# A change to a kernel

A Trainium2 kernel in Tile. Each change is traced through the code before it is run; then its result is given, and at the end why.

## The inputs

From the reference program:

~~~python
kernel_name = 'mk_prb_d1_jaxref_r4_92c536'
~~~

The reference program's inputs, by name, type and shape:

~~~text
L0_attn_x: float32 [4, 1024, 256]
L0_attn_W_qkv: float32 [256, 768]
L0_attn_b_qkv: float32 [768]
L0_attn_W_out: float32 [256, 256]
L0_attn_b_out: float32 [256]
L0_ffn_w_gate: float32 [16, 256]
L0_ffn_w1_e: float32 [16, 128, 256]
L0_ffn_w3_e: float32 [16, 128, 256]
L0_ffn_w2_e: float32 [16, 256, 128]
L0_ffn_w1_s: float32 [256, 256]
L0_ffn_w3_s: float32 [256, 256]
L0_ffn_w2_s: float32 [256, 256]
~~~

## The kernel

This version passes the check below. Parts that the changes do not touch are left out, as marked.

~~~python
from contextlib import ExitStack
import concourse.bass as bass
import concourse.tile as tile
from concourse import mybir
from concourse.masks import make_identity
from concourse._compat import with_exitstack
F32 = mybir.dt.float32
I32 = mybir.dt.int32
AF = mybir.ActivationFunctionType
ALU = mybir.AluOpType
AX = mybir.AxisListType
PSUM = bass.MemoryType.PSUM
P = 128
B, T, C = 4, 1024, 256
H, DH = 16, 16
NC_ = C // P
TT = T // P
NT = B * TT
NG = H // 4
E, F = 16, 128
FS = 256
G, EG = 4, 4
TOPK_G, TOPK = 2, 4
VS = DH + 1
VW = H * VS + 16
HALF = 512
QT = 4
SL = 256
R = SL // P
PAIRS = (NT * P * TOPK // P + E - 1 + R - 1) // R
TILES = PAIRS * R
SLOTS = TILES * P
WE = 2 * NC_ * F + C
STEPS = B * NG * 2 * TT
PROJECT = 29
ROUTE_FROM = 9
PUT_FROM = 33
TILES_FROM = 98
SHARED_FROM = 10
SHARED_FIRST = 9
RELOAD_AT = 110
GET_AHEAD = 3
FILL_FROM, FILLS = 9, 8
FFN_AHEAD = 3
# ... lines 45 to 63 left out
):
    nc = tc.nc
    xf = x.rearrange("b t c -> (b t) c")
    outf = out.rearrange("b t c -> (b t) c")
    keep = ctx.enter_context(tc.tile_pool(name="keep", bufs=1))
    dram = ctx.enter_context(tc.tile_pool(name="dram", bufs=1, space=bass.MemoryType.DRAM))
    banks = ctx.enter_context(tc.tile_pool(name="banks", bufs=8, space=PSUM))
    k = Kit(tc, banks)
    k.ident = keep.tile([P, P], F32, name="ident")
    make_identity(nc, k.ident)
    power = keep.tile([P, QT], F32, name="power")
    nc.gpsimd.memset(power, -0.5)
    k.slot_i = keep.tile([P, NT, TOPK], I32, name="slot_i")
    k.wk = keep.tile([P, NT, TOPK], F32, name="wk")
    k.tile_e = keep.tile([P, TILES], I32, name="tile_e")
    wqkv_sb = keep.tile([P, NC_, 3 * C + E], F32, name="wqkv_sb")
    bqk_sb = keep.tile([P, 2 * C], F32, name="bqk_sb")
    bv_sb = keep.tile([P, NC_], F32, name="bv_sb")
    wout_sb = keep.tile([P, NC_, C], F32, name="wout_sb")
    cos_sb = keep.tile([P, TT, DH], F32, name="cos_sb")
    sin_sb = keep.tile([P, TT, DH], F32, name="sin_sb")
    k.bo_sb = keep.tile([P, C], F32, name="bo_sb")
    k.w1s_sb = keep.tile([P, NC_, FS], F32, name="w1s_sb")
    k.w3s_sb = keep.tile([P, NC_, FS], F32, name="w3s_sb")
    k.w2s_sb = keep.tile([P, FS // P, C], F32, name="w2s_sb")
    k.xnd = dram.tile([NT * P, C], F32, name="xnd")
    k.xnTd = dram.tile([B, P, NC_, T], F32, name="xnTd")
    k.xs = dram.tile([SLOTS, C], F32, name="xs")
    k.ys = dram.tile([SLOTS, C], F32, name="ys")
    k.we = dram.tile([E * P, WE], F32, name="we")
    k.acc = dram.tile([NT * P, C], F32, name="acc")
    k.xf, k.outf = xf, outf
    att = Attention(ctx, k, wqkv_sb, bqk_sb, bv_sb, wout_sb, cos_sb, sin_sb)
    k.xnTp = ctx.enter_context(tc.tile_pool(name="xnTp", bufs=2))
    xnT = {}
    rt = tc.tile_pool(name="rt", bufs=1, side="right")
    rt_pool = rt.__enter__()
    logits = rt_pool.tile([P, NT, E], F32, name="logits", tag="logits")
    ff = ctx.enter_context(tc.tile_pool(name="ff", bufs=2))
# ... lines 103 to 106 left out
    wg2 = keep.tile([P, NC_, 2, E], F32, name="wg2")
# ... lines 108 to 119 left out
    att.xnT = xnT = norm.xnT
# ... lines 121 to 152 left out
    def weights():
        nc.scalar.dma_start(out=k.w1s_sb, in_=w1s.rearrange("(c p) f -> p c f", p=P))
        nc.scalar.dma_start(out=k.w3s_sb, in_=w3s.rearrange("(c p) f -> p c f", p=P))
        nc.scalar.dma_start(out=k.w2s_sb, in_=w2s.rearrange("(c p) h -> p c h", p=P))
        k.sp(wout_sb, w_out.rearrange("(c p) f -> p c f", p=P))
    def fill(n):
        if n == 0:
            k.zero = ff.tile([P, QT, C], F32, name="zero", tag="st")
            nc.gpsimd.memset(k.zero, 0.0)
        i0, i1 = n * PAIRS // FILLS, (n + 1) * PAIRS // FILLS
        ins = nc.scalar.dma_start(
            out=k.xs[i0 * SL : i1 * SL, :].rearrange("(i p r) c -> p i (r c)", p=P, r=R),
            in_=k.zero[:, :R, :].rearrange("p r c -> p (r c)").unsqueeze(1).to_broadcast(
                [P, i1 - i0, R * C]
            ),
        )
        tc.keep_in_program_order(ins)
# ... lines 170 to 173 left out
    def line_up(n):
        if n < 2 * NC_:
            i, c = divmod(n, NC_)
            w = (w1, w3)[i][c * P : (c + 1) * P, :].rearrange("p (e f) -> p e f", f=F)
            to = of_e[:, :, n * F : (n + 1) * F]
        else:
            w = w2.rearrange("p (e f) -> p e f", f=C)
            to = of_e[:, :, 2 * NC_ * F :]
        nc.scalar.dma_start(out=to, in_=w)
# ... lines 183 to 191 left out
    tiles, ex = None, None
# ... lines 193 to 197 left out
        n, first = done["shared"], SHARED_FIRST * len(shared) // (NT * P // SL)
# ... lines 199 to 215 left out
                done["tiles"] = step
        return now
    def ex_pool():
        return tc.tile_pool(name="ex", bufs=2, side="right")
    def advance():
        nonlocal routing
        if routing is not None and next(routing, "end") == "end":
            routing = None
            rt.__exit__(None, None, None)
    ex = ExitStack()
    now = pieces(0)
    for step in range(STEPS):
# ... lines 228 to 232 left out
        bits = []
# ... lines 234 to 238 left out
        if step > done.get("tiles", STEPS):
            if beside.got == 0:
                ex.close()
                beside.rows = att.rows = ctx.enter_context(
                    tc.tile_pool(name="gp", bufs=4, side="right")
# ... lines 244 to 246 left out
        then = pieces(step + 1) if step + 1 < STEPS else []
# ... lines 248 to 251 left out
class Kit:
    def __init__(self, tc, banks):
        self.tc, self.nc, self.banks = tc, tc.nc, banks
        self.last_sp = self.last_exp = None
        self.ranking = self.slots_known = False
        self.summed = self.shared_rows = 0
    def pe(self, ins):
        self.tc.keep_in_program_order(ins)
    def bank(self, shape, name):
        return self.banks.tile(shape, F32, name=name, tag="b")
    def sp(self, out, in_):
        ins = self.nc.sync.dma_start(out=out, in_=in_)
        self.tc.keep_in_program_order(ins)
        self.last_sp = ins.ins
    def paced(self, ins):
        self.tc.add_manual_dep(
            ins,
            self.pace.name,
            mybir.DependencyInfo(mybir.DependencyClass.Sync, mybir.DependencyReason.DATA),
            reason="pace",
        )
    def rows(self, dram, t, n):
        return dram[t * P : (t + n) * P, :].rearrange("(t p) c -> p t c", p=P)
class Norm:
    def __init__(self, k, att, ff, keep, logits, power):
        self.k, self.nc, self.att, self.ff = k, k.nc, att, ff
        self.logits, self.power = logits, power
        self.gates = {3: (2, 3, 4, 5), 5: (6, 7)}
        self.less = keep.tile([P, NT], F32, name="less")
        self.sq = keep.tile([P, NT], F32, name="sq")
        self.x4, self.xnT, self.part, self.lg = {}, {}, {}, {}
        self.mv, self.rstd, self.off, self.scaled = {}, {}, {}, None
    def load(self, q):
        k, att = self.k, self.att
        if q < 2:
            self.x4[q] = att.one.tile([P, QT, C], F32, name=f"x4_{q}", tag=("oc", "acc")[q])
        elif q < 6:
            of = att.qT if q < 4 else att.kT
            if q % 2 == 0:
                of[1, 0] = att.three.tile(
# ... lines 292 to 294 left out
        else:
            self.x4[q] = self.ff.tile([P, QT, C], F32, name=f"x4_{q}", tag="st")
        k.sp(self.x4[q], k.rows(k.xf, q * QT, QT))
    def stats(self, q):
        nc, ff = self.nc, self.ff
        mv = self.mv[q] = ff.tile([P, QT, 2], F32, name=f"mv_{q}", tag="mv", bufs=5)
        out = []
        for i in range(QT):
            st = ff.tile([P, nc.vector.BN_STATS_DIM], F32, name=f"st_{q}_{i}", tag="bn", bufs=4)
            out.append(lambda i=i, st=st: nc.vector.bn_stats(out=st, in_=self.x4[q][:, i, :]))
            out.append(lambda i=i, st=st: nc.vector.bn_aggr(out=mv[:, i, :], in_=st))
        return out
    def power_of(self, q):
        nc, ff, mv = self.nc, self.ff, self.mv[q]
        rstd = self.rstd[q] = ff.tile([P, QT], F32, name=f"rstd_{q}", tag="rstd", bufs=8)
        keep = self.k.tc.keep_in_program_order
        keep(nc.gpsimd.tensor_scalar_add(mv[:, :, 1], mv[:, :, 1], 1e-5))
        keep(nc.gpsimd.tensor_tensor(rstd, mv[:, :, 1], self.power, ALU.pow))
    def stats_later(self):
        nc, ff = self.nc, self.ff
        other = [
            self.att.pes.tile([P, HALF], F32, name=f"other_{i}", tag="es")[:, j * C : (j + 1) * C]
# ... lines 317 to 321 left out
        def total(q, i):
            n = q * QT + i
            keep(nc.scalar.activation(
                other[n % 2], self.x4[q][:, i, :], AF.Identity, accum_out=self.less[:, n : n + 1]
            ))
        def square(q, i):
            n = q * QT + i
            keep(nc.scalar.activation(
                other[2 + n % 2], self.x4[q][:, i, :], AF.Square,
                bias=self.less[:, n : n + 1], accum_out=self.sq[:, n : n + 1],
            ))
        def mean(q):
            less = self.less[:, q * QT : (q + 1) * QT]
            keep(nc.gpsimd.tensor_scalar_mul(less, less, -1.0 / C))
        def power(q):
            if q < first:
                self.power_of(q)
                off = self.off[q] = ff.tile([P, QT], F32, name=f"off_{q}", tag="off", bufs=6)
# ... lines 340 to 345 left out
            rstd = self.rstd[q] = ff.tile([P, QT], F32, name=f"rstd_{q}", tag="rstd", bufs=8)
            keep(nc.gpsimd.tensor_tensor(rstd, sq, self.power, ALU.pow))
            off = self.off[q] = ff.tile([P, QT], F32, name=f"off_{q}", tag="off", bufs=6)
            keep(nc.gpsimd.tensor_tensor(off, self.less[:, at], rstd, ALU.mult))
        first, last = 5, NT // QT
# ... lines 351 to 360 left out
        return out, on_vector, powers
    def first(self, q):
        nc = self.nc
        for op in self.stats(q):
# ... lines 365 to 375 left out
    def scale(self, q):
        nc = self.nc
        for i in range(QT):
            x = self.x4[q][:, i, :]
            scale = nc.scalar.activation(
                x, x, AF.Identity,
                bias=self.off[q][:, i : i + 1], scale=self.rstd[q][:, i : i + 1],
            )
            if q < 4:
                self.k.tc.keep_in_program_order(scale)
    def store(self, q):
        k = self.k
        k.sp(k.rows(k.xnd, q * QT, QT), self.x4[q])
    def turn(self, q, pair):
        nc, k = self.nc, self.k
        b, hf = divmod(q, 2)
        if hf == 0 and pair == 0 and b < 2:
            self.xnT[b] = k.xnTp.tile([P, NC_, T], F32, name=f"xnT_{b}", tag="xnT")
        if pair == 0:
            if b < 2:
                self.part[q] = self.xnT[b][:, :, hf * HALF : (hf + 1) * HALF]
            else:
                self.part[q] = self.att.one.tile(
                    [P, NC_, HALF], F32, name=f"xnTq_{q}", tag=("oc", "acc")[hf]
                )
        pt = k.bank([P, NC_, 2, P], f"pt_{q}_{pair}")
# ... lines 402 to 412 left out
    def gate(self, qs):
        nc, k = self.nc, self.k
        ps = k.bank([P, HALF], f"pg_{qs[0]}")
# ... lines 416 to 425 left out
        lg = self.ff.tile([P, R, C], F32, name=f"lg_{qs[0]}", tag="y", bufs=3)
# ... lines 427 to 430 left out
        ps = k.bank([P, QT, 4, 32], f"plg_{qs[0]}")
# ... lines 432 to 444 left out
    def moves(self, step):
        k = self.k
        q = step + 3
        if q < NT // QT:
            with k.tc.issue_after(k.last_exp or k.pace):
                self.scale(q)
        if step + 2 < NT // QT:
            self.store(step + 2)
        if 4 <= step + 1 < NT // QT:
            b, hf = divmod(step + 1, 2)
            k.sp(k.xnTd[b][:, :, hf * HALF : (hf + 1) * HALF], self.part[step + 1])
    def pieces(self, step, own):
        out = []
        if step + 2 < NT // QT:
            out += [lambda: self.turn(step + 2, 0), lambda: self.turn(step + 2, 1)]
        if own:
            out.append(own.pop(0))
        if step in self.gates:
            out.append(lambda: self.gate(self.gates[step]))
        if step - 1 in self.gates:
            out.append(lambda: self.logits_of(self.gates[step - 1]))
        return out + own
def route(k, one, logits, tensor):
# ... lines 468 to 471 left out
    def tile_(shape, name, tag=None, bufs=None):
        return one.tile(shape, F32, name=name, tag=tag or name, bufs=bufs)
    with k.tc.issue_after(k.rotary):
        before = tile_([P, P], "before")
# ... lines 476 to 482 left out
        step_i = one.tile([P, ns], I32, name="step_i")
# ... lines 484 to 486 left out
        tile_i = one.tile([P, TILES], I32, name="tile_i")
# ... lines 488 to 526 left out
    def rank(dst, vals, m, tag, eng):
        for d in range(1, m):
            ge = tile_([P, NT, m - d], f"ge_{tag}_{d}", tag="ge", bufs=2)
            nc.vector.tensor_tensor(ge, vals[:, :, : m - d], vals[:, :, d:], ALU.is_ge)
            eng.tensor_tensor(dst[:, :, d:], dst[:, :, d:], ge, ALU.add)
            eng.tensor_tensor(dst[:, :, : m - d], dst[:, :, : m - d], ge, ALU.subtract)
            yield
# ... lines 534 to 540 left out
    def each(a):
        return a.rearrange("p t g -> p (t g)").unsqueeze(2).to_broadcast([P, n, EG])
# ... lines 543 to 561 left out
    def by_tile():
        ps = k.bank([P, nb, P], "per_ps")
        for b in range(nb):
            k.pe(
                nc.tensor.matmul(
                    ps[:, b, :], lhsT=flat[:, b * P : (b + 1) * P], rhs=ones, start=True, stop=True
                )
            )
        nc.scalar.copy(per, ps)
        tensor.append(add_up)
    def add_up():
        ps = k.bank([P, NT, E], "ahead")
# ... lines 574 to 599 left out
        ahead.append(slot)
    tensor.append(by_tile)
    while not ahead:
        yield
    yield
# ... lines 605 to 608 left out
    nc.vector.tensor_tensor(
        more,
        counts.unsqueeze(2).to_broadcast(shape),
        steps.unsqueeze(1).to_broadcast(shape),
        ALU.is_gt,
    )
    yield
    nte = tile_([P, E], "nte")
    nc.vector.tensor_reduce(out=nte, in_=more, axis=AX.X, op=ALU.add)
    yield
    frm = tile_([P, E], "frm")
# ... lines 620 to 626 left out
    yield
    part = tile_([P, E, E], "part", tag="ge", bufs=2)
    nc.vector.tensor_tensor(part, lower, nte.unsqueeze(1).to_broadcast([P, E, E]), ALU.mult)
    yield
    nc.vector.tensor_reduce(out=frm, in_=part, axis=AX.X, op=ALU.add)
    end = tile_([P, E], "end")
    nc.vector.tensor_tensor(end, frm, nte, ALU.add)
    nc.vector.tensor_single_scalar(frm, frm, float(P), op=ALU.mult)
    yield
    nc.vector.tensor_tensor(slot, slot, frm.unsqueeze(1).to_broadcast([P, NT, E]), ALU.add)
    yield
    def take(vals, dst):
        for i in range(TOPK):
            of = tile_([P, NT, E], f"of_{i}", tag="ge", bufs=2)
            nc.vector.scalar_tensor_tensor(of, rk, float(i), vals, ALU.is_equal, ALU.mult)
            yield
            nc.vector.tensor_reduce(out=dst[:, :, i], in_=of, axis=AX.X, op=ALU.add)
            yield
    slot_k = tile_([P, NT, TOPK], "slot_k", tag="allow")
    yield from take(slot, slot_k)
    nc.vector.tensor_copy(k.slot_i, slot_k)
    k.slots_known = True
    yield
    ended = [tile_([P, TILES], f"ended_{i}") for i in range(2)]
    nc.gpsimd.memset(ended[0], 0.0)
    for e in range(E):
        nc.vector.scalar_tensor_tensor(
            ended[(e + 1) % 2], tile_f, end[:, e : e + 1], ended[e % 2], ALU.is_ge, ALU.add
        )
        yield
# ... lines 657 to 661 left out
    wsum = tile_([P, NT], "wsum")
    nc.vector.tensor_reduce(out=wsum, in_=wk, axis=AX.X, op=ALU.add)
    nc.vector.tensor_scalar_add(wsum, wsum, 1e-6)
    yield
    nc.vector.reciprocal(wsum, wsum)
    yield
    nc.vector.tensor_tensor(wk, wk, wsum.unsqueeze(2).to_broadcast([P, NT, TOPK]), ALU.mult)
class Beside:
    def __init__(self, k, xnT, ff):
        self.k, self.nc, self.tc, self.xnT, self.ff = k, k.nc, k.tc, xnT, ff
        self.rows4, self.held, self.later = {}, [], []
        self.got = self.put_next = 0
        self.back = {1}
        self.yg = self.sum = None
    def tick(self):
        due, self.later = self.later, []
        for f in due:
            f()
    def flush(self):
        while self.later or self.held:
            if self.held:
                self.add()
            self.tick()
    def hidden(self, xT, ws, tag):
        nc, k = self.nc, self.k
        ph = k.bank([P, 2, SL], f"ph_{tag}")
        share = SL // len(ws)
        for n in range(2):
            for r, w in enumerate(ws):
                at = slice(r * share, (r + 1) * share)
                for c in range(NC_):
                    k.pe(
                        nc.tensor.matmul(
                            ph[:, n, at], lhsT=w[n][:, c, :], rhs=xT[:, c, at],
                            start=(c == 0), stop=(c == NC_ - 1),
                        )
                    )
        th = self.ff.tile([P, SL], F32, name=f"th_{tag}", tag="th")
        nc.scalar.activation(th, ph[:, 0, :], AF.Tanh, scale=0.5)
        nc.vector.scalar_tensor_tensor(th, th, 1.0, ph[:, 0, :], ALU.add, ALU.mult)
        gu = self.ff.tile([P, SL], F32, name=f"gu_{tag}", tag="gu", bufs=3)
        nc.vector.tensor_tensor(gu, th, ph[:, 1, :], ALU.mult)
        return gu
    def shared_units(self):
        units = []
        for blk in range(NT * P // SL):
            units += self.shared_block(blk)
        return units
    def shared_block(self, blk):
        k, nc = self.k, self.nc
        b, at = divmod(blk * SL, T)
        st = {"gu": []}
        def half(c, n):
            ph = k.bank([P, SL], f"ph_s{blk}_{c}_{n}")
            w = (k.w1s_sb, k.w3s_sb)[n]
            for i in range(NC_):
                k.pe(
                    nc.tensor.matmul(
                        ph, lhsT=w[:, i, c * P : (c + 1) * P],
                        rhs=self.xnT[b][:, i, at : at + SL],
                        start=(i == 0), stop=(i == NC_ - 1),
                    )
                )
            return ph
        def gate(c):
            def run():
                if c == 0:
                    st["x"] = self.ff.tile([P, R, C], F32, name=f"xb_{blk}", tag="y", bufs=3)
                    k.sp(st["x"], k.rows(k.xf, blk * R, R))
                    nc.gpsimd.tensor_tensor(
                        st["x"], st["x"], k.bo_sb.unsqueeze(1).to_broadcast([P, R, C]), ALU.add
                    )
                if at == 0 and c == 0:
                    self.want(b)
                ph = half(c, 0)
                th = st["th"] = self.ff.tile([P, SL], F32, name=f"th_s{blk}_{c}", tag="th")
                nc.scalar.activation(th, ph, AF.Tanh, scale=0.5)
                nc.vector.scalar_tensor_tensor(th, th, 1.0, ph, ALU.add, ALU.mult)
            return run
        def up(c):
            def run():
                ph = half(c, 1)
                gu = self.ff.tile([P, SL], F32, name=f"gu_s{blk}_{c}", tag="gu", bufs=3)
                nc.vector.tensor_tensor(gu, st["th"], ph, ALU.mult)
                st["gu"].append(gu)
            return run
        def last(r):
            def run():
                po = k.bank([P, C], f"pso_{blk}_{r}")
                for c in range(FS // P):
                    k.pe(
                        nc.tensor.matmul(
                            po, lhsT=st["gu"][c][:, r * P : (r + 1) * P], rhs=k.w2s_sb[:, c, :],
                            start=(c == 0), stop=(c == FS // P - 1),
                        )
                    )
                x = st["x"][:, r, :]
                nc.vector.scalar_tensor_tensor(x, po, 0.5, x, ALU.mult, ALU.add)
                if r == R - 1:
                    self.later.append(store)
            return run
        def store():
            k.sp(k.rows(k.acc, blk * R, R), st["x"])
            k.shared_rows = (blk + 1) * R
        return [gate(0), up(0), gate(1), up(1)] + [last(r) for r in range(R)]
    def want(self, b):
        for n in range(1, B):
            if n not in self.back and n <= min(b + 1, B - 2):
                self.reload(n)
    def reload(self, b):
        k = self.k
        self.back.add(b)
        self.xnT[b] = k.xnTp.tile([P, NC_, T], F32, name=f"xnTb_{b}", tag="xnT")
        k.sp(self.xnT[b], k.xnTd[b])
    def fetch(self, q):
        k = self.k
        self.rows4[q] = self.ff.tile([P, QT, C], F32, name=f"rows_{q}", tag="st")
        k.sp(self.rows4[q], k.rows(k.xnd, q * QT, QT))
    def put(self):
        k, nc, tc = self.k, self.nc, self.tc
        i = self.put_next
        self.put_next += 1
        t, kk = divmod(i, TOPK)
        q = t // QT
        if i == 0:
            self.fetch(0)
            self.fetch(1)
        elif i % (QT * TOPK) == 0 and q + 1 < NT // QT:
            self.fetch(q + 1)
        put = nc.gpsimd.indirect_dma_start(
# ... lines 792 to 797 left out
        tc.add_to_no_dep_group("put", put.ins)
        tc.declare_no_dep(put.ins, group="put", reason="rows of their own")
    def expert_units(self, ex):
        k, nc, tc = self.k, self.nc, self.tc
        got, xTs, gus = {}, {}, {}
        def load(i):
            with tc.issue_after(k.last_sp):
                xg = ex.tile([P, R, C], F32, name=f"xg_{i}", tag="xg")
                nc.sync.dma_start(
                    out=xg, in_=k.xs[i * SL : (i + 1) * SL, :].rearrange("(r p) c -> p r c", r=R)
                )
                w = ex.tile([P, R, WE], F32, name=f"w_{i}", tag="w", bufs=3)
                for r in range(R):
                    n = i * R + r
                    e = nc.sync.value_load(k.tile_e[0:1, n : n + 1], min_val=0, max_val=E - 1)
                    last = nc.sync.dma_start(out=w[:, r, :], in_=k.we[bass.ds(e * P, P), :])
            k.last_sp = last.ins
            got[i] = (xg, w)
        def turn(i):
            xg = got[i][0]
            pt = k.bank([P, NC_, R, P], f"ext_{i}")
            for c in range(NC_):
                for r in range(R):
                    k.pe(nc.tensor.transpose(pt[:, c, r, :], xg[:, r, c * P : (c + 1) * P], k.ident))
            xT = self.ff.tile([P, QT, C], F32, name=f"xT_{i}", tag="st")
            xTs[i] = xT[:, :NC_, :]
            nc.scalar.copy(xTs[i], pt.rearrange("p c r n -> p c (r n)"))
        def outer(i):
            py = k.bank([P, R, C], f"exy_{i}")
            for r in range(R):
                k.pe(
                    nc.tensor.matmul(
                        py[:, r, :], lhsT=gus[i][:, r * P : (r + 1) * P],
                        rhs=got[i][1][:, r, 2 * NC_ * F :], start=True, stop=True,
                    )
                )
            y = self.ff.tile([P, R, C], F32, name=f"y_{i}", tag="y", bufs=3)
            nc.scalar.activation(y, py, AF.Copy, scale=0.5)
            self.later.append(
                lambda: k.sp(
                    k.ys[i * SL : (i + 1) * SL, :].rearrange("(r p) c -> p r c", r=R), y
                )
            )
        def gate_and_up(i):
            gu = 2 * NC_ * F
            return [
                got[i][1][:, r, :gu].rearrange("p (n c f) -> n p c f", n=2, c=NC_) for r in range(R)
            ]
        def pair_of(i):
            def run():
                if i == 0:
                    for n in range(FFN_AHEAD - 1):
                        load(n)
                    turn(0)
                if i:
                    outer(i - 1)
                if i + FFN_AHEAD - 1 < PAIRS:
                    load(i + FFN_AHEAD - 1)
                if i + 1 < PAIRS:
                    turn(i + 1)
                gus[i] = self.hidden(xTs[i], gate_and_up(i), f"r{i}")
            return run
        return [pair_of(i) for i in range(PAIRS)] + [lambda: outer(PAIRS - 1)]
    def get(self):
        k, nc, tc = self.k, self.nc, self.tc
        if self.got == NT * TOPK:
            return
        t, kk = divmod(self.got, TOPK)
        self.got += 1
        if kk == 0:
            assert k.shared_rows > t
            self.yg = self.rows.tile([P, TOPK, C], F32, name=f"yg_{t}", tag="yg", bufs=3)
            self.sum = self.rows.tile([P, 1, C], F32, name=f"sum_{t}", tag="sum")
            k.sp(self.sum, k.rows(k.acc, t, 1))
        get = nc.gpsimd.indirect_dma_start(
            out=self.yg[:, kk, :],
# ... lines 874 to 878 left out
        self.held.append((t, kk, self.yg, self.sum))
    def add(self):
        k, nc = self.k, self.nc
        if len(self.held) <= GET_AHEAD and self.got < NT * TOPK:
            return
        if not self.held:
            return
        t, kk, yg, sm = self.held.pop(0)
        nc.vector.scalar_tensor_tensor(
            sm[:, 0, :], yg[:, kk, :], k.wk[:, t, kk : kk + 1], sm[:, 0, :], ALU.mult, ALU.add
        )
        if kk == TOPK - 1:
            to = k.acc if t >= NT - TT else k.outf
            def store():
                k.sp(k.rows(to, t, 1), sm)
                k.summed = t + 1
            self.later.append(store)
class Attention:
    def __init__(self, ctx, k, wqkv_sb, bqk_sb, bv_sb, wout_sb, cos_sb, sin_sb):
        tc = k.tc
        nc = self.nc = k.nc
        self.k = k
        self.wqkv_sb, self.bqk_sb, self.bv_sb, self.wout_sb = wqkv_sb, bqk_sb, bv_sb, wout_sb
        self.cos_sb, self.sin_sb = cos_sb, sin_sb
        one = self.one = ctx.enter_context(tc.tile_pool(name="at1", bufs=1))
        self.two = ctx.enter_context(tc.tile_pool(name="at2", bufs=2))
        self.three = ctx.enter_context(tc.tile_pool(name="at3", bufs=3))
        self.pes = ctx.enter_context(tc.tile_pool(name="at_e", bufs=10))
        self.pads = []
        for i in range(2):
            pad = one.tile([P, 2 * H, 32], F32, name=f"pad_{i}")
            nc.gpsimd.memset(pad, 0.0)
            nc.gpsimd.memset(pad[:, H:, DH : DH + 1], 1.0)
            self.pads.append(pad)
        self.mxs = []
        for i in range(3):
            mx = one.tile([P, 4, 4, 32], F32, name=f"mx_{i}")
            nc.gpsimd.memset(mx, 0.0)
            self.mxs.append(
                (mx[:, :, :, DH : DH + 1], one.tile([P, 4, 4, 1], F32, name=f"mx2_{i}"), mx)
            )
        self.mx_at = 0
        self.qT, self.kT, self.vv, self.q2, self.mx_of, self.o_tok = {}, {}, {}, {}, {}, {}
        self.av, self.accs, self.stores, self.parts = {}, {}, [], []
        self.groups = [(b, g) for b in range(B) for g in range(NG)]
        self.at = 0
        self.late, self.then = [], []
    def product(self, b, t, parts=(0, 1)):
        nc, k = self.nc, self.k
        if parts == (1,):
            self.product_v(b, t)
            return
        if t == 0:
            for gp in range(2):
                if (b, gp) in self.qT:
                    continue
                self.qT[b, gp] = self.three.tile([P, 2, T], F32, name=f"qT_{b}_{gp}", tag="qT")
                self.kT[b, gp] = self.three.tile([P, 2, T], F32, name=f"kT_{b}_{gp}", tag="kT")
            self.vv[b] = self.two.tile([P, TT, VW], F32, name=f"vv_{b}", tag="vv")
            ones = self.vv[b][:, :, : H * VS].rearrange("p t (h d) -> p t h d", d=VS)
            nc.gpsimd.memset(ones[:, :, :, DH:], 1.0)
            nc.gpsimd.memset(self.vv[b][:, :, H * VS :], 1.0)
        pqk = k.bank([P, HALF], f"pqk_{b}_{t}")
        self.weigh(pqk, b, t, 0)
        if 1 in parts:
            pv = k.bank([P, C + E], f"pv_{b}_{t}")
            self.weigh(pv, b, t, HALF)
        if b == 0:
            qk, rot = [
                self.pes.tile([P, HALF], F32, name=f"{n}_{b}_{t}", tag="es").rearrange(
                    "p (h d) -> p h d", d=DH
                )
                for n in ("qk", "rot")
            ]
        else:
            qk, rot = [
                self.two.tile([P, 2 * H, DH], F32, name=f"{n}_{b}_{t}", tag=n, bufs=1)
                for n in ("qk", "rot")
            ]
        k.added = nc.vector.tensor_tensor(
            qk.rearrange("p h d -> p (h d)"), pqk, self.bqk_sb, ALU.add
        ).ins
        self.qk = qk, rot
        if 1 in parts:
            self.keep_v(b, t, pv)
    def weigh(self, ps, b, t, at):
        nc, k = self.nc, self.k
        w = ps.shape[-1]
        for c in range(NC_):
            k.pe(
                nc.tensor.matmul(
                    ps,
                    lhsT=self.xnT[b][:, c, t * P : (t + 1) * P],
                    rhs=self.wqkv_sb[:, c, at : at + w],
                    start=(c == 0),
                    stop=(c == NC_ - 1),
                )
            )
    def product_v(self, b, t):
        pv = self.k.bank([P, C], f"pv_{b}_{t}")
        self.weigh(pv, b, t, HALF)
        self.keep_v(b, t, pv)
    def keep_v(self, b, t, pv):
        nc = self.nc
        nc.scalar.copy(
            self.vv[b][:, t, : H * VS].rearrange("p (h d) -> p h d", d=VS)[:, :, :DH],
            pv[:, :C].rearrange("p (h d) -> p h d", d=DH),
        )
        if b == 0:
            nc.scalar.copy(self.logits[:, t, :], pv[:, C:])
    def rotate(self, b, t):
        nc, (qk, rot) = self.nc, self.qk
        hd = DH // 2
        eng = nc.vector if b == 0 and t % 2 == 0 else nc.gpsimd
        pad = self.pads[t % 2]
        for d0, s0 in ((0, hd), (hd, 0)):
            eng.tensor_tensor(
                rot[:, :, d0 : d0 + hd],
                qk[:, :, s0 : s0 + hd],
                self.sin_sb[:, t, d0 : d0 + hd].unsqueeze(1).to_broadcast([P, 2 * H, hd]),
                ALU.mult,
            )
        eng.tensor_tensor(
            qk, qk, self.cos_sb[:, t, :].unsqueeze(1).to_broadcast([P, 2 * H, DH]), ALU.mult
        )
        self.k.rotary = eng.tensor_tensor(pad[:, :, :DH], qk, rot, ALU.add).ins
    def fold(self):
        nc, k = self.nc, self.k
        ps = k.bank([P, C], "pbv")
        same = self.two.tile([P, NC_, P], F32, name="bv_same", tag="rot", bufs=1)
        nc.gpsimd.tensor_copy(same, self.bv_sb.unsqueeze(2).to_broadcast([P, NC_, P]))
        for c in range(NC_):
            k.pe(
                nc.tensor.matmul(
                    ps, lhsT=same[:, c, :], rhs=self.wout_sb[:, c, :],
                    start=(c == 0), stop=(c == NC_ - 1),
                )
            )
        nc.vector.tensor_tensor(k.bo_sb, k.bo_sb, ps, ALU.add)
    def turn_unit(self, b, t):
        nc, k = self.nc, self.k
        pad = self.pads[t % 2]
        ks = slice(t * P, (t + 1) * P)
        for dst, g0 in ((self.qT, 0), (self.kT, NG)):
            pt = k.bank([P, NG, P], f"ptr_{b}_{t}_{g0}")
            for g in range(NG):
                h = 4 * (g0 + g)
                k.pe(
                    nc.tensor.transpose(
                        pt[:, g, :], pad[:, h : h + 4, :].rearrange("p h d -> p (h d)"), k.ident
                    )
                )
            for gp in range(2):
                copy = nc.scalar.copy(dst[b, gp][:, :, ks], pt[:, 2 * gp : 2 * gp + 2, :])
                if b == 0:
                    k.tc.keep_in_program_order(copy)
    def max_one(self, b, g, s, j):
        nc, k = self.nc, self.k
        qt, hf = divmod(s, 2)
        if (b, g, qt // 4) not in self.mx_of:
            self.mx_of[b, g, qt // 4] = self.mxs[self.mx_at % 3]
            self.mx_at += 1
        ps = k.bank([P, HALF], f"pm_{b}_{g}_{s}_{j}")
        rows = slice(32 * j, 32 * j + 32)
        k.pe(
            nc.tensor.matmul(
                ps,
                lhsT=self.qT[b, g // 2][rows, g % 2, qt * P : (qt + 1) * P],
                rhs=self.kT[b, g // 2][rows, g % 2, hf * HALF : (hf + 1) * HALF],
                start=True,
                stop=True,
            )
        )
        k.pace = nc.vector.tensor_reduce(
            out=self.mx_of[b, g, qt // 4][hf][:, qt % 4, j, :],
            in_=ps,
            axis=AX.X,
            op=ALU.max,
        ).ins
    def max_off(self, b, g, qh):
        nc, k = self.nc, self.k
        first, second, mx = self.mx_of[b, g, qh]
        nc.vector.tensor_tensor(first, first, second, ALU.max)
        ps = k.bank([P, HALF], f"pmt_{b}_{g}_{qh}")
        for i in range(4):
            k.pe(
                nc.tensor.transpose(
                    ps[:, i * P : (i + 1) * P], mx[:, i].rearrange("p j d -> p (j d)"), k.ident
                )
            )
        self.q2[b, g, qh] = self.three.tile([P, HALF], F32, name=f"q2_{b}_{g}_{qh}", tag="q2")
        nc.vector.tensor_tensor(
            self.q2[b, g, qh],
            self.qT[b, g // 2][:, g % 2, qh * HALF : (qh + 1) * HALF],
            ps,
            ALU.subtract,
        )
    def exp_one(self, b, g, s, j):
        nc, k = self.nc, self.k
        qh, kc = divmod(s, TT)
        ps = k.bank([P, HALF], f"ps_{b}_{g}_{s}_{j}")
        rows = slice(32 * j, 32 * j + 32)
        k.pe(
            nc.tensor.matmul(
                ps,
                lhsT=self.kT[b, g // 2][rows, g % 2, kc * P : (kc + 1) * P],
                rhs=self.q2[b, g, qh][rows, :],
                start=True,
                stop=True,
            )
        )
        e = self.pes.tile([P, HALF], F32, name=f"es_{b}_{g}_{s}_{j}", tag="es")
        k.last_exp = nc.scalar.activation(e, ps, AF.Exp, scale=DH**-0.5).ins
        return e
    def av_part(self, half):
        nc, k = self.nc, self.k
        b, g, s, es, part = self.late[0]
        qh, kc = divmod(s, TT)
        if kc == 0 and part == 0:
            self.av[b, g, qh] = k.bank([P, HALF], f"av_{b}_{g}_{qh}")
        av = self.av[b, g, qh]
        cols = slice(0, HALF) if half == 2 else slice(half * SL, (half + 1) * SL)
        for j in range(4):
            h = 4 * g + j
            k.pe(
                nc.tensor.matmul(
                    av[32 * j : 32 * j + 32, cols],
                    lhsT=self.vv[b][:, kc, h * VS : h * VS + 32],
                    rhs=es[j][:, cols],
                    start=(kc == 0),
                    stop=(kc == TT - 1 and half > 0),
                )
            )
        self.late[0][4] += 1 + half // 2
        if self.late[0][4] < 2:
            return
        self.late.pop(0)
        if kc == TT - 1:
            oT = self.one.tile([P, HALF], F32, name=f"oT_{b}_{g}_{qh}", tag="oT")
            nc.scalar.copy(oT, av)
            self.then.append(lambda: self.normalise(b, g, qh, oT))
    def normalise(self, b, g, qh, oT):
        nc, k = self.nc, self.k
        if (b, qh) not in self.o_tok:
            self.o_tok[b, qh] = self.one.tile([P, 4, C], F32, name=f"ot_{b}_{qh}", tag=f"ot{qh}")
        ps = k.bank([P, 4, 4, 32], f"po_{b}_{g}_{qh}")
        for i in range(4):
            k.pe(
                nc.tensor.transpose(
                    ps[:, i].rearrange("p j d -> p (j d)"), oT[:, i * P : (i + 1) * P], k.ident
                )
            )
        rd = self.two.tile([P, 4, 4], F32, name=f"rd_{b}_{g}_{qh}", tag="rd")
        nc.vector.reciprocal(rd, ps[:, :, :, DH])
        nc.vector.tensor_tensor(
            self.o_tok[b, qh][:, :, g * 64 : (g + 1) * 64].rearrange("p i (j d) -> p i j d", j=4),
            ps[:, :, :, :DH],
            rd.unsqueeze(3).to_broadcast([P, 4, 4, DH]),
            ALU.mult,
        )
    def fetch_acc(self, b, qh):
        k = self.k
        t1 = b * TT + qh * 4 + 4
        assert k.shared_rows >= t1 and (b + 1 < B or k.summed >= t1)
        if b + 1 < B or qh == 0:
            self.accs[b, qh] = self.one.tile([P, 4, C], F32, name=f"acc_{b}_{qh}", tag="acc")
        else:
            self.accs[b, qh] = self.rows.tile([P, 4, C], F32, name=f"acc_{b}_{qh}", bufs=1)
        k.sp(self.accs[b, qh], k.rows(k.acc, b * TT + qh * 4, 4))
    def finish(self, b, qh):
        nc, k = self.nc, self.k
        oc = self.one.tile([P, NC_, 4, P], F32, name=f"oc_{b}_{qh}", tag="oc")
        def turn():
            for c in range(NC_):
                pt = k.bank([P, 4, P], f"pf_{b}_{qh}_{c}")
                for i in range(4):
                    k.pe(
                        nc.tensor.transpose(
                            pt[:, i, :], self.o_tok[b, qh][:, i, c * P : (c + 1) * P], k.ident
                        )
                    )
                nc.scalar.copy(oc[:, c], pt)
        acc = self.accs[b, qh]
        def product(i):
            py = k.bank([P, C], f"py_{b}_{qh}_{i}")
            for c in range(NC_):
                k.pe(
                    nc.tensor.matmul(
                        py, lhsT=oc[:, c, i, :], rhs=self.wout_sb[:, c, :],
                        start=(c == 0), stop=(c == NC_ - 1),
                    )
                )
            nc.vector.tensor_tensor(acc[:, i, :], acc[:, i, :], py, ALU.add)
            if i == 3:
                to = k.outf if b == B - 1 else k.acc
                self.stores.append(lambda: k.sp(k.rows(to, b * TT + qh * 4, 4), acc))
        return [turn] + [lambda i=i: product(i) for i in range(4)]
    def max_round(self, b, g, s):
        for j in range(4):
            self.max_one(b, g, s, j)
    def projects(self, at):
        b, r = divmod(at + B * NG * 2 * TT - PROJECT, NG * 2 * TT)
        b -= B - 1
        return (b, r // 2) if b < B and b > 0 and r < 2 * TT and r % 2 == 0 else None
    def own(self, at):
        n, s = divmod(at, 2 * TT)
        b, g = self.groups[n]
        out = []
        if n == 0 and s < 7:
            for r in (s,) if s < 6 else (6, 7):
                out.append(lambda r=r: self.max_round(b, g, TT + r))
        if at == 9:
            out.append(self.fold)
        if s == (7 if n == 0 else 2):
            out.append(lambda: self.max_off(b, g, 1))
        if s == 10 and n + 1 < len(self.groups):
            out.append(lambda: self.max_off(*self.groups[n + 1], 0))
        if s % 8 == 3 and at > 3:
            out.append(lambda: self.then.pop(0)())
        if self.projects(at):
            b1, t1 = self.projects(at)
            out.append(lambda: self.product(b1, t1, (0,)))
            out.append(lambda: self.rotate(b1, t1))
        if self.projects(at - 1):
            out.append(lambda: self.product(*self.projects(at - 1), (1,)))
        if self.projects(at - 3):
            out.append(lambda: self.turn_unit(*self.projects(at - 3)))
        if g == 0 and b > 0 and s == 5:
            self.parts = self.finish(b - 1, 1)
        last = 13 if b + 1 < B else 14
        if g == NG - 1 and s == last:
            self.parts = self.finish(b, 0)
        if self.parts:
            out.append(self.parts.pop(0))
        if at == STEPS - 1:
            out += self.parts
            self.parts = []
        return out
    def step(self, units, more, bits):
        k = self.k
        n, s = divmod(self.at, 2 * TT)
        self.at += 1
        b, g = self.groups[n]
        nxt = self.groups[n + 1] if n + 1 < len(self.groups) else None
        while self.stores:
            self.stores.pop(0)()
        bits, n_bits, hooks = list(bits), len(bits), 0
        def hook(ins):
            nonlocal hooks
            k.pace = ins
            hooks += 1
            with k.tc.issue_after(ins):
                while bits and 4 * (n_bits - len(bits)) < n_bits * hooks:
                    bits.pop(0)()
        def between():
            for unit in units:
                unit()
            if self.late and self.late[0][4]:
                self.av_part(1)
        es = [None] * 4
        for first in range(2):
            for j in range(4):
                if nxt is None:
                    if first == 0:
                        es[j] = self.exp_one(b, g, s, j)
                        hook(k.last_exp)
                elif j % 2 == first:
                    es[j] = self.exp_one(b, g, s, j)
                else:
                    self.max_one(*nxt, s, j)
                    hook(k.pace)
            if first == 0:
                between()
        if self.late:
            whole = more or nxt is None or self.late[0][2] % TT == 0
            self.av_part(2 if whole else 0)
        self.late.append([b, g, s, es, 0])
        if g == NG - 1 and s == (7 if b + 1 < B else 12):
            self.fetch_acc(b, 0)
        if g == 0 and b > 0 and s == 3:
            self.fetch_acc(b - 1, 1)
    def last_steps(self):
        b = B - 1
        self.fetch_acc(b, 1)
        while self.late:
            self.av_part(1 if self.late[0][4] else 2)
        while self.stores:
            self.stores.pop(0)()
        while self.then:
            self.then.pop(0)()
        for part in self.finish(b, 1):
            part()
        while self.stores:
            self.stores.pop(0)()
def _rope_tables():
    import numpy as np
    d = np.arange(0, DH, 2, dtype=np.float32) / np.float32(DH)
    inv = (np.float32(1.0) / np.power(np.float32(10000.0), d)).astype(np.float32)
    f = np.arange(T, dtype=np.float32)[:, None] * inv[None, :]
    c, s = np.cos(f), np.sin(f)
    return (
        np.concatenate([c, c], axis=1).astype(np.float32),
        np.concatenate([-s, s], axis=1).astype(np.float32),
    )
def kernel(**inputs):
    import numpy as np
    import concourse.bacc as bacc
    from concourse.bass_utils import run_bass_kernel_spmd
    def a(name):
        return np.asarray(inputs["L0_" + name])
    cos, sin = _rope_tables()
    given = {
        "x": a("attn_x"),
        "w_qkv": a("attn_W_qkv"),
        "b_qkv": a("attn_b_qkv"),
        "w_out": a("attn_W_out"),
        "b_out": a("attn_b_out"),
        "w_gate": a("ffn_w_gate").T,
        "w1": a("ffn_w1_e").transpose(2, 0, 1).reshape(C, E * F),
        "w3": a("ffn_w3_e").transpose(2, 0, 1).reshape(C, E * F),
        "w2": a("ffn_w2_e").transpose(2, 0, 1).reshape(F, E * C),
        "w1s": a("ffn_w1_s").T,
        "w3s": a("ffn_w3_s").T,
        "w2s": a("ffn_w2_s").T,
        "cos": cos,
        "sin": sin,
    }
    nc = bacc.Bacc("TRN2", target_bir_lowering=False, num_devices=1)
    arrays, args = {}, []
    for name, v in given.items():
        v = np.ascontiguousarray(v)
        arrays[f"in_{name}_dram"] = v
        args.append(
            nc.dram_tensor(
                f"in_{name}_dram", v.shape, mybir.dt.from_np(v.dtype), kind="ExternalInput"
            ).ap()
        )
    args.append(nc.dram_tensor("out_0_dram", (B, T, C), F32, kind="ExternalOutput").ap())
# ... lines 1317 to 1321 left out
~~~

## The check

Each version is built for the chip and then run in the instruction-level simulator with its race detector on. The run must end, and the outputs must be finite and agree with the reference within bounds. A version can fail by a data race, a semaphore race, a deadlock, NaN or inf, wrong values, a read of memory that it has not written, or a refusal by the build. The simulator fills memory that was never written with NaN and refuses most reads of bytes that still belong to an earlier tile. Tile gives a tile its slot at its first write; tiles of one tag take their slots in the order in which the code first writes them, while other ready work may be reordered; a deadlock over slots is found when the kernel is built. The race detector takes semaphore waits and drains, with what follows from them, as order. Queue order serves between TensorE's matmuls and transposes, except in the row-tile case below; on another engine it does not order a compute instruction's write after an earlier compute instruction's read, whatever the distance. It also counts as data races, when nothing orders them, two engines on one PSUM bank and 32-partition quadrant, reads included; two matmuls from different row tiles of one tiling mode into one bank and quadrant; and two Pool instructions in which different Q7 cores both read or both write the same 16 partitions, the cores being counted from each operand's start partition. A wait on an engine's compute instruction covers its earlier compute instructions. Most reads of SBUF or PSUM bytes last written under another tensor's name are refused, padding included.

## Change 1, to the kernel above

~~~diff
--- before.py
+++ after.py
@@ -1113,7 +1113,9 @@
         if self.late[0][4] < 2:
             return
         self.late.pop(0)
-        if kc == TT - 1:
+        if (b, g, s) == (B - 1, NG - 1, 2 * TT - 1):
+            self.last_av = av
+        elif kc == TT - 1:
             oT = self.one.tile([P, HALF], F32, name=f"oT_{b}_{g}_{qh}", tag="oT")
             nc.scalar.copy(oT, av)
             self.then.append(lambda: self.normalise(b, g, qh, oT))
@@ -1170,9 +1172,46 @@
                 )
             nc.vector.tensor_tensor(acc[:, i, :], acc[:, i, :], py, ALU.add)
             if i == 3:
-                to = k.outf if b == B - 1 else k.acc
-                self.stores.append(lambda: k.sp(k.rows(to, b * TT + qh * 4, 4), acc))
+                self.stores.append(lambda: k.sp(k.rows(k.acc, b * TT + qh * 4, 4), acc))
         return [turn] + [lambda i=i: product(i) for i in range(4)]
+    def turn_chunk(self, qh, c, tiles=range(4)):
+        nc, k = self.nc, self.k
+        n = len(tiles)
+        if tiles[0] == 0:
+            self.oc = self.one.tile([P, NC_, 4, P], F32, name=f"oc_{qh}_{c}", tag="oc")
+        pt = k.bank([P, n, P], f"pf_{qh}_{c}_{tiles[0]}")
+        for i in range(n):
+            k.pe(
+                nc.tensor.transpose(
+                    pt[:, i, :],
+                    self.o_tok[B - 1, qh][:, tiles[i], c * P : (c + 1) * P],
+                    k.ident,
+                )
+            )
+        nc.scalar.copy(self.oc[:, c, tiles[0] : tiles[0] + n, :], pt)
+    def add_chunk(self, qh, c, pairs=range(2)):
+        nc, k = self.nc, self.k
+        if c == 0 and qh == 0:
+            self.first = k.xnTp.tile([P, NC_, T], F32, name="first", tag="xnT").rearrange(
+                "p c (t n) -> p c t n", t=4
+            )
+        acc = self.first[:, qh] if c == 0 else self.accs[B - 1, qh]
+        for pr in pairs:
+            py = k.bank([P, 2, C], f"pyl_{qh}_{c}_{pr}")
+            for i in range(2):
+                k.pe(
+                    nc.tensor.matmul(
+                        py[:, i, :], lhsT=self.oc[:, c, 2 * pr + i, :],
+                        rhs=self.wout_sb[:, c, :], start=True, stop=True,
+                    )
+                )
+            part = acc[:, 2 * pr : 2 * pr + 2, :]
+            if c == 0:
+                nc.scalar.copy(part, py)
+            else:
+                nc.vector.tensor_tensor(part, part, py, ALU.add)
+                t0 = (B - 1) * TT + qh * 4 + 2 * pr
+                self.stores.append(lambda t0=t0, part=part: k.sp(k.rows(k.outf, t0, 2), part))
     def max_round(self, b, g, s):
         for j in range(4):
             self.max_one(b, g, s, j)
@@ -1205,24 +1244,38 @@
             out.append(lambda: self.turn_unit(*self.projects(at - 3)))
         if g == 0 and b > 0 and s == 5:
             self.parts = self.finish(b - 1, 1)
-        last = 13 if b + 1 < B else 14
-        if g == NG - 1 and s == last:
-            self.parts = self.finish(b, 0)
+        if b + 1 < B:
+            if g == NG - 1 and s == 13:
+                self.parts = self.finish(b, 0)
+        else:
+            turn = {(2, 7): (0, 0), (2, 12): (1, 0), (3, 12): (0, 1)}
+            add = {(2, 8): (0, 0, (0,)), (2, 9): (0, 0, (1,)), (2, 13): (1, 0, (0,)),
+                   (2, 14): (1, 0, (1,)), (3, 13): (0, 1, (0,)), (3, 14): (0, 1, (1,))}
+            if (g, s) in turn:
+                out.append(lambda: self.turn_chunk(*turn[g, s]))
+            if (g, s) in add:
+                out.append(lambda: self.add_chunk(*add[g, s]))
         if self.parts:
             out.append(self.parts.pop(0))
-        if at == STEPS - 1:
-            out += self.parts
-            self.parts = []
         return out
     def step(self, units, more, bits):
-        k = self.k
+        nc, k = self.nc, self.k
         n, s = divmod(self.at, 2 * TT)
         self.at += 1
         b, g = self.groups[n]
         nxt = self.groups[n + 1] if n + 1 < len(self.groups) else None
         while self.stores:
             self.stores.pop(0)()
-        bits, n_bits, hooks = list(bits), len(bits), 0
+        bits = list(bits)
+        if (b, g) == (B - 1, NG - 1) and 4 <= s < 8:
+            qh, pr = divmod(s - 4, 2)
+            def early():
+                part = self.accs[b, qh][:, 2 * pr : 2 * pr + 2, :]
+                nc.vector.tensor_tensor(
+                    part, part, self.first[:, qh, 2 * pr : 2 * pr + 2, :], ALU.add
+                )
+            bits.append(early)
+        n_bits, hooks = len(bits), 0
         def hook(ins):
             nonlocal hooks
             k.pace = ins
@@ -1253,22 +1306,47 @@
             whole = more or nxt is None or self.late[0][2] % TT == 0
             self.av_part(2 if whole else 0)
         self.late.append([b, g, s, es, 0])
-        if g == NG - 1 and s == (7 if b + 1 < B else 12):
+        if g == NG - 1 and b + 1 < B and s == 7:
             self.fetch_acc(b, 0)
+        if g == NG - 1 and b + 1 == B and s in (0, 1):
+            self.fetch_acc(b, s)
         if g == 0 and b > 0 and s == 3:
             self.fetch_acc(b - 1, 1)
     def last_steps(self):
-        b = B - 1
-        self.fetch_acc(b, 1)
+        nc, k = self.nc, self.k
+        b, g, qh = B - 1, NG - 1, 1
         while self.late:
             self.av_part(1 if self.late[0][4] else 2)
         while self.stores:
             self.stores.pop(0)()
-        while self.then:
-            self.then.pop(0)()
-        for part in self.finish(b, 1):
-            part()
-        while self.stores:
+        assert not self.then
+        oT = self.one.tile([P, HALF], F32, name="oT_last", tag="oT")
+        nc.scalar.copy(oT[:, :SL], self.last_av[:, :SL])
+        nc.vector.tensor_copy(oT[:, SL:], self.last_av[:, SL:])
+        for pr in range(2):
+            ps = k.bank([P, 2, 4, 32], f"po_last_{pr}")
+            for i in range(2):
+                k.pe(
+                    nc.tensor.transpose(
+                        ps[:, i].rearrange("p j d -> p (j d)"),
+                        oT[:, (2 * pr + i) * P : (2 * pr + i + 1) * P],
+                        k.ident,
+                    )
+                )
+            rd = self.two.tile([P, 2, 4], F32, name=f"rd_last_{pr}", tag="rd")
+            nc.vector.reciprocal(rd, ps[:, :, :, DH])
+            nc.vector.tensor_tensor(
+                self.o_tok[b, qh][:, 2 * pr : 2 * pr + 2, g * 64 : (g + 1) * 64].rearrange(
+                    "p i (j d) -> p i j d", j=4
+                ),
+                ps[:, :, :, :DH],
+                rd.unsqueeze(3).to_broadcast([P, 2, 4, DH]),
+                ALU.mult,
+            )
+        for pr in range(2):
+            self.turn_chunk(qh, 1, range(2 * pr, 2 * pr + 2))
+        for pr in range(2):
+            self.add_chunk(qh, 1, (pr,))
             self.stores.pop(0)()
 def _rope_tables():
     import numpy as np
~~~

### Trace

1. Hunks in diff order.
   - `av_part`: the entry (3, 3, 15) keeps its PSUM bank in `self.last_av`, with no `oT` and no `normalise`.
   - `finish`: its store always goes to `k.acc`.
   - New `turn_chunk`: tag "oc" (pool `one`, bufs=1), a bank `pf_*`, and reads of `o_tok[3, qh]`.
   - New `add_chunk`: tile "first" in `xnTp` (tag "xnT", bufs=2), banks `pyl_*`, `accs[3, qh]`, and stores to `outf`.
   - `own`: for b = 3 the tables `turn` and `add` replace `finish(3, 0)`, and the leftover parts at the last step go.
   - `step`: `early` pieces at (3, 3, 4..7) add `self.first` into `accs`, and `fetch_acc(3, 0/1)` moves to s = 0 and 1.
   - `last_steps`: split copies into `oT`, normalise in two halves, chunk 1 of qh = 1, and the stores.

2. `av_part`. Does another path still expect a `then` entry for the last group? In the last group `nxt is None`, so `whole` is true and entry s is consumed at the end of step s+1. Entry (3,2,15) ends at (3,3,0) and pops at s = 3. Entry (3,3,7) ends at s = 8 and pops at s = 11. Entry (3,3,15) is consumed in `last_steps` with `last_av` set, so `assert not self.then` holds.

3. `finish`. The remaining calls are `finish(b - 1, 1)` with b-1 ≤ 2 and `finish(b, 0)` with b+1 < B. The old conditional already chose `k.acc` for those. The last of them, `finish(2, 1)`, starts at (3,0,5) and has its five parts at s = 5..9, so dropping the flush at `STEPS - 1` loses nothing.

4. `turn_chunk` sources. Chunk 0 takes columns 0..127, which are groups g = 0 and 1.
   - `o_tok[3,0]` g=1 is written at (1,11), before (2,7).
   - `o_tok[3,1]` g=1 is written at (2,3), before (2,12).
   - Chunk 1 for qh = 0 needs g=2 (written at (2,11)) and g=3 (written at (3,11)), before (3,12).
   - Chunk 1 for qh = 1 needs g=2 (at (3,3)) and g=3, written in `last_steps` before the transposes.

   Every source is written first.

5. `turn_chunk` destination. "oc" has one slot. First writes come at (2,7), (2,12), (3,12) and in `last_steps`; reads of each tile come at (2,8)-(2,9), (2,13)-(2,14), (3,13)-(3,14) and at the end. In `last_steps` the second call has `tiles[0] == 2`, so `if tiles[0] == 0` keeps the same `self.oc`. `pt` is [P, 4, P] or [P, 2, P], 2 or 1 KiB, within a bank. The names `oc_0_0` and similar repeat names that `finish` used; the Trainium skill does not say how names are treated, and no verdict is put on it.

6. `add_chunk` shapes. "first" is [P, 2, 1024] rearranged to [P, 2, 4, 256]; `self.first[:, qh]` is [P, 4, 256]; `part` is [P, 2, 256], matching `py` at 2 KiB. Each matmul has start and stop true on its own columns. The second clears bits over the whole bank, but the first never accumulates again, and its data remain, as the Trainium skill's PSUM page states (only bits are cleared). This closes.

7. `add_chunk` allocation. How many times is "first" made? The test is `if c == 0 and qh == 0:`, with no condition on `pairs`. The calls for qh = 0, c = 0 come from
   `(2, 8): (0, 0, (0,)), (2, 9): (0, 0, (1,))`.
   - (2,8): the test is true, so tile A is made. `acc = self.first[:, 0]`, pr = 0, and `nc.scalar.copy(part, py)` writes A[:, 0, 0:2, :].
   - (2,9): the test is true again, so `self.first` becomes a new tile B. With pr = 1 the copy writes B[:, 0, 2:4, :].
   - (2,13): qh = 1, no new tile; writes B[:, 1, 0:2, :].
   - (2,14): writes B[:, 1, 2:4, :].

   So B has three of its four quarters written, and the quarter [0, 0:2] was written only in A.

8. Who reads that quarter? `early` at (3,3,4) has `divmod(0, 2)` = (0, 0) and reads `self.first[:, 0, 0:2, :]`. `self.first` is B by then, since Python looks it up when the piece runs and no later call replaces it: (3,13), (3,14) and `last_steps` have c = 1. The other three trips (0,1), (1,0), (1,1) read written quarters. Hence `early` for s = 4 reads 2 KiB per partition that B never received.

9. Could the slot save it? Tag "xnT" has two slots, previously holding the `xnT` tiles of 8 KiB. If B takes the slot other than A's, the quarter holds an earlier `xnT` tile's bytes. If B takes A's own slot after A's release, the bytes still belong to A, an earlier tile. Nothing copies A into B. Either placement is a read of another tile's data.

10. `fetch_acc` moved. It asserts `k.summed >= 28` at step 240 and `>= 32` at step 241. The rate of `get` and `add` per step is in lines left out (around 239 to 246), so this cannot be settled here. `accs[3,0]` takes tag "acc" after `acc_2_1`, whose store is queued around step 202; `accs[3,1]` lives in `self.rows`. Both fetches precede the `early` reads at s = 4..7.

11. `last_steps`. ScalarE and VectorE both read the bank of `last_av`, which would be a collision if simultaneous; dependencies at bank level serialise two engines on one bank. The halves `oT[:, :SL]` and `oT[:, SL:]` cover all 512 columns, and transposes 0..3 read them after. `rd` is [P, 2, 4] and matches `ps[:, :, :, DH]`. VectorE takes one PSUM tensor in each instruction. Stores: (3,13) and (3,14) append qh = 0 stores, drained at the next step or at the start of the stores loop; the two final ones are popped one by one. All rows 24..31 are written once.

12. Weighing. The fault of steps 7 to 9 depends on no schedule: the second allocation at (3,2,9) strands the first pair, and `early` at (3,3,4) must read an unwritten part of the new tile. The open point is the `summed` assertion, which rests on unseen lines. The remaining new accesses close. The forecast is a refused read of bytes that hold another tile's data.

Verdict before the run: it reads memory that it has not written, or goes out of bounds (chance of passing: 4 in 100).

### Result

The version read memory that it had not written, or went out of bounds.

~~~text
RuntimeError: Attempt to read data for sbuf tensor first_15255 (id: 1860) accessed memory that's potentially conflicting with
  - xnTb_3_6809 (line 774, id: 829)
~~~

## Trying a fix

Step 7 found this fault, and step 8 its reader. `first_15255` (id 1860) is the second tile, and its unwritten quarter still belongs to `xnTb_3_6809` (id 829, line 774). The allocation must happen only in the call that holds pair 0; `turn_chunk` already has such a guard.

~~~diff
--- before.py
+++ after.py
@@ -1192,5 +1192,5 @@
     def add_chunk(self, qh, c, pairs=range(2)):
         nc, k = self.nc, self.k
-        if c == 0 and qh == 0:
+        if c == 0 and qh == 0 and pairs[0] == 0:
             self.first = k.xnTp.tile([P, NC_, T], F32, name="first", tag="xnT").rearrange(
                 "p c (t n) -> p c t n", t=4
~~~

Only the call at (2,8) now makes `first`, so the calls at (2,8), (2,9), (2,13) and (2,14) fill all four quarters of one tile before `early` reads them. One tile fewer asks for an "xnT" slot, so space does not grow. The assertions on `k.summed` passed during the first build. What remains is a second fault that the refused read hid, in the last steps or the final stores; none is visible. Chance of passing: 91 in 100.

The patched version passed the check.

The run confirms that one allocation of `first` is enough; the patched version was not run on a chip. The patch cures the fault: pair 1 now goes into the tile that pair 0 was written to, so `early` reads products. It gives up no part of the change. No other printed place needs mending, as `turn_chunk` already guards its own tile.

## Why change 1 failed

The rule comes from the check's terms: most reads of bytes that still belong to an earlier tile are refused. Before the change no `first` tile existed: `product` in `finish` summed both chunks in one PSUM bank and added `py` straight into `acc`. A chip (not run) would be harmed by the failing version: it adds normalised inputs left by `k.sp(self.xnT[b], k.xnTd[b])` to two output row tiles and drops their chunk 0 product, giving wrong numbers.

The trace in hindsight. The forecast was right, and by the real cause. Steps 7 and 8 decided it, and they hold. Step 9 left two placements open; the message settles it, since the bytes belonged to an `xnT` tile, not to the first "first" tile. Step 10 left the `k.summed` assertion open because the lines that pace `get` and `add` are not printed; the program was built and reached the simulator, so the assertion held. Step 5's doubt about repeated "oc" names is settled likewise for the build. The patched version's pass shows that the refused read hid no second fault that the check finds.

To carry over. When a helper that allocates a tile is split over several calls, run each call through the allocation's condition, and confirm that every part which a later read takes was written into the very tile that the name stands for at that read. More than one call may make a tile, so long as no part that is still to be read through that name stays behind in an earlier one.
